# A change to a kernel

A Trainium2 kernel in raw Bass. Each change is traced through the code before it is run; then its result is given, and at the end why.

## The inputs

From the reference program:

~~~python
kernel_name = 'mk_sandwich_d1_jaxref_r8_e04fa8'
_drawn_inputs = setup_inputs
def setup_inputs(seed: int=0):
    np.random.seed(seed)
    _w = jnp.asarray
    def _L0_attn_setup():
        import jax, jax.numpy as jnp
        import numpy as np
        DIM = 256
        HIDDEN = 256
        HEADS = 4
        HD = HIDDEN // HEADS
        EPS = 1e-06
        BATCH = 4
        SEQ = 256
        key = jax.random.key(seed)
        k0, k1, k2, k3 = jax.random.split(key, 4)
        s = 0.02
        x = jax.random.normal(k0, (BATCH, SEQ, DIM), dtype=jnp.float32)
        W_in = jax.random.normal(k1, (HIDDEN, DIM), dtype=jnp.float32) * s
        W_gate = jax.random.normal(k2, (4 * HIDDEN, HIDDEN), dtype=jnp.float32) * s
        b_gate = jnp.zeros((4 * HIDDEN,), dtype=jnp.float32)
        rms_w = jnp.ones((HD,), dtype=jnp.float32)
        W_out = jax.random.normal(k3, (DIM, HIDDEN), dtype=jnp.float32) * s
        return {'x': x, 'W_in': W_in, 'W_gate': W_gate, 'b_gate': b_gate, 'rms_w': rms_w, 'W_out': W_out}
    _L0_attn_in = _L0_attn_setup()
    def _L0_ffn_setup():
        import jax, jax.numpy as jnp
        import numpy as np
        ALPHA = 1.702
        LIMIT = 7.0
        TOP_K = 4
        B, S, H = (1, 128, 256)
        E, D = (16, 256)
        key = jax.random.key(seed)
        ks = jax.random.split(key, 7)
        s = 0.02
        return {'hidden_states': jax.random.normal(ks[0], (B, S, H), dtype=jnp.float32), 'router_weight': jax.random.normal(ks[1], (E, H), dtype=jnp.float32) * s, 'router_bias': jax.random.normal(ks[2], (E,), dtype=jnp.float32) * s, 'gate_up_proj': jax.random.normal(ks[3], (E, H, 2 * D), dtype=jnp.float32) * s, 'gate_up_proj_bias': jax.random.normal(ks[4], (E, 2 * D), dtype=jnp.float32) * s, 'down_proj': jax.random.normal(ks[5], (E, D, H), dtype=jnp.float32) * s, 'down_proj_bias': jax.random.normal(ks[6], (E, H), dtype=jnp.float32) * s}
    _L0_ffn_in = _L0_ffn_setup()
    _d = {'L0_attn_x': _L0_attn_in['x'], 'L0_attn_W_in': _L0_attn_in['W_in'], 'L0_attn_W_gate': _L0_attn_in['W_gate'], 'L0_attn_b_gate': _L0_attn_in['b_gate'], 'L0_attn_rms_w': _L0_attn_in['rms_w'], 'L0_attn_W_out': _L0_attn_in['W_out'], 'L0_ffn_router_weight': _L0_ffn_in['router_weight'], 'L0_ffn_router_bias': _L0_ffn_in['router_bias'], 'L0_ffn_gate_up_proj': _L0_ffn_in['gate_up_proj'], 'L0_ffn_gate_up_proj_bias': _L0_ffn_in['gate_up_proj_bias'], 'L0_ffn_down_proj': _L0_ffn_in['down_proj'], 'L0_ffn_down_proj_bias': _L0_ffn_in['down_proj_bias']}
    _x0 = _d['L0_attn_x']
    _d['L0_attn_x'] = jax.random.normal(jax.random.fold_in(jax.random.key(seed), 1), (16, 256, 256), dtype=_x0.dtype)
    del _x0
    return _d
def setup_inputs(seed=0):
    import zlib
    import numpy as np
    out = dict(_drawn_inputs(seed))
    spreads = {'L0_attn_b_gate': (0.0, 0.1), 'L0_attn_rms_w': (1.0, 0.2)}
    factors = {}
    for name, (base, spread) in spreads.items():
        noise = np.random.default_rng([zlib.crc32(name.encode()), seed]).standard_normal(out[name].shape)
        drawn = base * np.exp(spread * noise) if base else spread * noise
        out[name] = jnp.asarray(drawn.astype(out[name].dtype))
    for name, factor in factors.items():
        out[name] = (out[name] * factor).astype(out[name].dtype)
    return out
~~~

## The kernel

This version passes the check below. Parts that the changes do not touch are left out, as marked.

~~~python
import concourse.bass as bass
from concourse import mybir
from contextlib import ExitStack
import numpy as np
P = 128
BATCH, SEQ, DIM = 16, 256, 256
TOKENS = BATCH * SEQ
HEADS, HD = 4, 64
PAIRS = 2
KT = DIM // P
BLK = 512
BT = BLK // P
NBLK = TOKENS // BLK
NTILE = TOKENS // P
GATES = 4 * DIM
CHUNKS = GATES // P
E, TOPK, FF = 16, 4, 256
ROW = DIM + 2 * E
REGION = TOKENS + P
PAD0 = E * REGION
ZROWS = TOKENS * TOPK
TILES = -(-(ZROWS + E * (P - 1)) // P)
UN = 4
TURNS = -(-TILES // UN)
TILES = TURNS * UN
LIMIT, ALPHA = 7.0, 1.702
LN_EPS, RMS_EPS = 1e-5, 1e-6
MAGIC = float(0x5F3759DF)
PART = 1024
PARTS_GU, PARTS_DN = E * KT * 2 * FF // PART, E * KT * DIM // PART
PARTS = PARTS_GU + PARTS_DN
LATE = 6
EARLY_SPLIT = 6
X_BITS, A_BITS = 11, 9
PER_TURN = 96
C_IDENT, C_HALF, C_IOTA, C_BASE, C_DEST, C_SEL = 0, 128, 130, 146, 162, 178
C_TILE = C_SEL + 8 * P
C_TRI16 = C_TILE + TILES
C_PAD = C_TRI16 + E
C_DUMP = C_PAD + ROW
C_LEN = C_DUMP + UN
B_TRI, B_ONE, B_PICK = 0, 128, 256
B_LEN = B_PICK + E * P
def constants():
    c = np.zeros((P, C_LEN), np.float32)
    p = np.arange(P)
    c[:, C_IDENT:C_IDENT + P] = np.eye(P)
    c[:, C_HALF:C_HALF + 2] = (p[:, None] // HD) == np.arange(2)
    c[:, C_IOTA:C_IOTA + E] = np.arange(E)
    c[:, C_BASE:C_BASE + E] = np.arange(E) * REGION
    c[:, C_DEST:C_DEST + BT * TOPK] = (TOPK * (P * np.arange(BT)[None, :, None] + p[:, None, None])
                                       + np.arange(TOPK)).reshape(P, -1)
    for j in range(BT):
        for q in range(PAIRS):
            for half in range(2):
                lo = C_SEL + (j * PAIRS + q) * P + half * HD
                c[j * HEADS + 2 * q + half, lo:lo + HD] = 1.0
    c[:, C_TILE:C_TILE + TILES] = np.arange(TILES)
    c[:E, C_TRI16:C_TRI16 + E] = np.arange(E)[:, None] <= np.arange(E)
    c[:, C_PAD + DIM:C_PAD + DIM + E] = 2 * ZROWS
    c[:, C_DUMP:C_DUMP + UN] = ZROWS + P * np.arange(UN) + p[:, None]
    b = np.zeros((P, B_LEN), np.float32)
    b[:, B_TRI:B_TRI + P] = p[:, None] < p
    b[:, B_ONE:B_ONE + P] = 1.0
    for e in range(E):
        for part in range(3):
            b[32 * part + e, B_PICK + e * P:B_PICK + (e + 1) * P] = 1.0
    return c, b
class Link:
    def __init__(self, eng, sem):
        self.eng, self.sem, self.n, self.turn = eng, sem, 0, 0
    def __call__(self, ins, apart=False):
        ins.then_inc(self.sem, 1)
        self.n += 1
        self.eng.wait_ge(self.sem, self.n + self.turn)
        if apart:
            self.eng.nop(nofuse=True)
    def send(self, ins):
        ins.then_inc(self.sem, 1)
        self.n += 1
        return self.n + self.turn
    def wait(self, count):
        self.eng.wait_ge(self.sem, count)
    def start(self, i, per):
        self.turn, self.per, self.first = i * per, per, self.n
    def stop(self, turns):
        assert self.n - self.first == self.per, (self.n - self.first, self.per)
        self.n, self.turn = self.first + self.per * turns, 0
def build(nc, x, w_in, w_gate, b_gate, rms_w, w_out, w_router, b_router, w_gu, b_gu, w_dn, b_dn,
# ... lines 90 to 92 left out
    ALU = mybir.AluOpType
    ACT = mybir.ActivationFunctionType
    AX = mybir.AxisListType.X
    ds = bass.ds
    ctx = ExitStack()
    with ctx:
        def sb(name, shape, dt=f32):
            return ctx.enter_context(nc.sbuf_tensor(name, shape, dt))
        def sem(name):
            return ctx.enter_context(nc.semaphore(name))
        routed = nc.dram_tensor("routed", [PAD0 + P, ROW], f32, kind="Internal").ap()
        expert_out = nc.dram_tensor("expert_out", [ZROWS + UN * P, DIM], f32, kind="Internal").ap()
        X = sb("X", [P, NTILE, DIM])
        W = sb("W", [P, (PARTS + 2) * PART])
        K = sb("K", [P, C_LEN])
        KB = sb("KB", [P, B_LEN], bf16)
# ... lines 109 to 111 left out
        Bdn = sb("Bdn", [E, DIM])
        tab_row = sb("tab_row", [1, TILES], i32)
        tab_e = sb("tab_e", [1, TILES], i32)
        tab_pad = sb("tab_pad", [1, E], i32)
        small = sb("small", [P, 1024])
        arena = sb("arena", [P, 12080])
        PS = ctx.enter_context(nc.psum_tensor("PS", [P, 8, 512], f32))
# ... lines 119 to 123 left out
        def cut(n, parts=P):
            lo = at[0]
            at[0] += n
            assert at[0] <= 12080
            return arena[0:parts, lo:lo + n]
# ... lines 129 to 146 left out
        xh, xl, ah, al = [[cut(DIM // 2).bitcast(f16).rearrange("p (k t) -> p k t", k=KT) for _ in range(2)]
                          for _ in range(4)]
        gate = [cut(FF) for _ in range(2)]
        up = [cut(FF) for _ in range(2)]
        sg = [cut(FF) for _ in range(2)]
        glu = [cut(FF) for _ in range(2)]
        act_ = [cut(FF) for _ in range(2)]
# ... lines 154 to 166 left out
        def tiny(n, dt=f32, parts=P):
            lo = sat[0]
            sat[0] += n
            assert sat[0] <= 1024
            v = small[0:parts, lo:lo + n]
            return v if dt == f32 else v.bitcast(dt)
# ... lines 173 to 205 left out
        before = sb("before", [P, E], bf16)
        mstep = sb("mstep", [P, E])
        ended = xT[0:E, 0, 0:TILES]
        rowf = xT[0:1, 1, 0:TILES]
        s_const, s_w, s_moe, s_gate = sem("s_const"), sem("s_w"), sem("s_moe"), sem("s_gate")
        s_late, squared, peak_ready, peak_mm = sem("s_late"), sem("squared"), sem("peak_ready"), sem("peak_mm")
# ... lines 212 to 225 left out
        slot_ready = sem("slot_ready")
        rows_sent = [sem(f"rows_sent{b}") for b in range(2)]
        rows_free = sem("rows_free")
        v_link = sem("v_link")
        cnt_mm, nt_ready, end_mm, cmp_ready = sem("cnt_mm"), sem("nt_ready"), sem("end_mm"), sem("cmp_ready")
        tab_mm, tab_ready, pad_sent = sem("tab_mm"), sem("tab_ready"), sem("pad_sent")
        xg_in = [sem(f"xg_in{u}") for u in range(UN)]
        tr_mm, xh_ready, xl_ready, gu_mm = sem("tr_mm"), sem("xh_ready"), sem("xl_ready"), sem("gu_mm")
        gate_ready, sg_ready, act_ready = sem("gate_ready"), sem("sg_ready"), sem("act_ready")
        aT_mm, ah_ready, al_ready, y2_mm = sem("aT_mm"), sem("ah_ready"), sem("al_ready"), sem("y2_mm")
        y2_ready = sem("y2_ready")
        dst_copied, dst_ready = sem("dst_copied"), sem("dst_ready")
        y_sent = [sem(f"y_sent{u}") for u in range(UN)]
        z_in = [sem(f"z_in{u}") for u in range(4)]
        zs_ready, zs_free = sem("zs_ready"), sem("zs_free")
        zz_ready, zz_free = sem("zz_ready"), sem("zz_free")
        sT_mm, sT_ready = sem("sT_mm"), sem("sT_ready")
        rz_ready, yz_ready, yo_ready = sem("rz_ready"), sem("yz_ready"), sem("yo_ready")
        out_sent, ws_ready = sem("out_sent"), sem("ws_ready")
        block = ctx.enter_context(nc.Block())
        x_v = x.rearrange("(n p) d -> p n d", p=P)
        out_v = out.rearrange("(n p) d -> p n d", p=P)
        def steps(eng, step, link=None, per=0):
            step(0, 0), step(1, 1)
            turns = (NBLK - 3) // 2
            with eng.Fori(0, turns) as i:
                if link:
                    link.start(i, per)
                step(2 * i + 2, 2, i)
                step(2 * i + 3, 3, i)
            if link:
                link.stop(turns)
            for s in range(2 + 2 * turns, NBLK + 2):
                step(s, s)
        def experts(eng, first, n):
            _, values = nc.values_load_multi_w_load_instructions(
                tab_e[0:1, ds(first, n)], engines=[eng], min_val=0, max_val=E - 1,
                skip_runtime_bounds_check_because="the table holds counts, capped at the last expert")
            return values
        def tiles(eng, step, link=None, per=0, name=None):
            def run(first, lo, hi, at, i=None):
                known = experts(name, at, min(hi, TILES) - first) if name else None
                for uj in range(lo, hi):
                    j = uj if i is None else UN * i + uj
                    if name:
                        step(j, uj, i, known[uj - first] if uj - first < len(known) else None,
                             known[uj - 3 - first] if uj - 3 >= first else None)
                    else:
                        step(j, uj, i)
            run(0, 0, UN + 2, 0)
            with eng.Fori(0, TURNS - 2) as i:
                if link:
                    link.start(i, per)
                run(UN - 1, UN + 2, 2 * UN + 2, UN * i + (UN - 1), i)
            if link:
                link.stop(TURNS - 2)
            run(TILES - 5, TILES - 2, TILES + 3, TILES - 5)
        def source(c):
            return W[:, ds((c + 2) * PART, PART)]
        def halves(c, down):
            both = W16[:, ds(c * (2 * PART), 2 * PART)].rearrange("p (e h x) -> p h e x", e=2 if down else 1, h=2)
            return both[:, 0, :, :], both[:, 1, :, :]
        def on(s0, lag):
            return 0 <= s0 - lag < NBLK
        @block.sync
        def _(sp):
            sp.sem_inc(rows_free, 2)
            sp.sem_inc(low_done, 2)
            sp.sem_inc(squared, 1)
            sp.sem_inc(zs_free, 2)
            sp.sem_inc(zz_free, 2)
            sp.sem_inc(y2_ready, 2)
            sp.sem_inc(yz_ready, 2)
            def load_x(b):
                sp.dma_start(X[:, BT * b:BT * (b + 1), :], x_v[:, BT * b:BT * (b + 1), :]).then_inc(s_x[b % 2], 16)
            sp.dma_start(WiT, w_in).then_inc(s_gate, 16)
            sp.dma_start(WgT, w_gate).then_inc(s_gate, 16)
            load_x(0)
            sp.dma_start(K[:, :], cst).then_inc(s_const, 16)
            load_x(1)
            sp.dma_start(KBf, cstb).then_inc(s_const, 16)
            sp.dma_start(WoT, w_out).then_inc(s_w, 16)
            sp.dma_start(WrT, w_router).then_inc(s_w, 16)
            sp.dma_start(bG, b_gate).then_inc(s_w, 16)
            sp.dma_start(rmsw, rms_w).then_inc(s_w, 16)
            sp.dma_start(bR, b_router).then_inc(s_w, 16)
            for b in range(2, NBLK):
                sp.wait_ge(s_x[b % 2], 16 * (b // 2))
                load_x(b)
            sp.dma_start(Bdn[:, :], b_dn).then_inc(s_moe, 16)
            sp.wait_ge(kb_ready, 1)
            def load_weights(lo, hi, done):
                w, first = (w_gu, 0) if lo < PARTS_GU else (w_dn, PARTS_GU)
                sp.dma_start(W[:, (lo + 2) * PART:(hi + 2) * PART],
                             w[:, (lo - first) * PART:(hi - first) * PART]).then_inc(done, 16)
            for c in range(0, PARTS - LATE, 2):
                load_weights(c, c + 2, s_moe)
            sp.wait_ge(bias_zero, 1)
            for part in range(3):
                sp.dma_start(bias_src[32 * part:32 * part + E, :], b_gu).then_inc(bias_in, 16)
            sp.wait_ge(before_ready, NBLK + 1)
            for c in range(PARTS - LATE, PARTS, 2):
                load_weights(c, c + 2, s_late)
            sp.wait_ge(tab_ready, 1)
            pad = K[:, C_PAD:C_PAD + ROW]
            for e in range(E):
                first = sp.value_load(tab_pad[0:1, e:e + 1], min_val=e * REGION, max_val=e * REGION + TOKENS)
                sp.dma_start(routed[ds(first, P), :], pad).then_inc(pad_sent, 16)
            sp.dma_start(routed[PAD0:PAD0 + P, :], pad).then_inc(pad_sent, 16)
            sp.wait_ge(pad_sent, 16 * (E + 1))
            for b in range(2):
                sp.wait_ge(rows_sent[b], 16 * BT * TOPK * NBLK // 2)
            def load_tile(j, u):
                r = sp.value_load(tab_row[0:1, ds(j, 1)], min_val=0, max_val=PAD0)
                sp.dma_start(xg[u], routed[ds(r, P), :]).then_inc(xg_in[u], 16)
# ... lines 341 to 350 left out
            def load_z(n, u):
                sp.dma_start(zin[u], z_v[ds(n, 1), :, :, :].rearrange("n p k d -> (n p) k d")).then_inc(z_in[u], 16)
# ... lines 353 to 360 left out
        def _(pe):
# ... lines 362 to 369 left out
            def transposes_x(t):
                pe.wait_ge(xn_ready, t + 1)
                for k in range(KT):
                    for j in range(BT):
                        last = nc.tensor.transpose(PS[:, k, j * P:(j + 1) * P], xn[:, j, k * P:(k + 1) * P], ident)
                    last.then_inc(xT_mm, 1)
            def gates(t, c, first):
                if c == 0:
                    pe.wait_ge(xT_ready, 2 * t + 2)
                if first or c >= 2:
                    pe.wait_ge(gate_act, 8 * t + (c - 1))
                for k in range(KT):
                    last = mm(PS[:, 2 + c % 2, :], WcT[:, k, c * P:(c + 1) * P], xT[:, k, :],
                              start=(k == 0), stop=(k == KT - 1))
                last.then_inc(gate_mm, 1)
            def mean_square(t):
                pe.wait_ge(csq_ready, t + 1)
                for j in range(BT):
                    for q in range(PAIRS):
                        last = mm(PS[:, 6, HEADS * j + 2 * q:HEADS * j + 2 * q + 2], csq[:, q, j * P:(j + 1) * P],
                                  K[:, C_HALF:C_HALF + 2], start=True, stop=True)
                last.then_inc(ms_mm, 1)
            def rms_transpose(t):
                pe.wait_ge(rms_ready, t + 1)
                nc.tensor.transpose(PS[0:BT * HEADS, 6, P:2 * P], rs[:, BT:BT + BT * HEADS], ident).then_inc(rT_mm, 1)
            def rms_spread(t, later):
                pe.wait_ge(rT_ready, t + 1)
                if later:
                    pe.wait_ge(yn_ready, t)
                for q in range(PAIRS):
                    for j in range(BT):
                        lo = C_SEL + (j * PAIRS + q) * P
                        last = mm(PS[:, 4 + q, j * P:(j + 1) * P], K[0:BT * HEADS, lo:lo + P], rT,
                                  start=True, stop=True)
                last.then_inc(rb_mm, 1)
            def out_product(t):
                pe.wait_ge(h_ready, t + 1)
                for j in range(BT):
                    for q in range(PAIRS):
                        last = mm(PS[:, 4 + j // 2, (j % 2) * DIM:(j % 2 + 1) * DIM], hT[:, q, j * P:(j + 1) * P],
                                  WoT[:, q, :], start=(q == 0), stop=(q == PAIRS - 1))
                last.then_inc(y_mm, 1)
            def transposes_x2(t, rw):
                pe.wait_ge(x2_ready, t + 1)
                for k in range(KT):
                    for j in range(BT):
                        last = nc.tensor.transpose(PS[:, k, j * P:(j + 1) * P], rw[:, j, k * P:(k + 1) * P], ident)
                    last.then_inc(x2T_mm, 1)
            def logits(t):
                pe.wait_ge(x2T_ready, 2 * t + 2)
                for j in range(BT):
                    for k in range(KT):
                        last = mm(PS[:, 7, E * j:E * (j + 1)], x2T[:, k, j * P:(j + 1) * P], WrT[:, k, :],
                                  start=(k == 0), stop=(k == KT - 1))
                last.then_inc(log_mm, 1)
            def ranks(t):
                pe.wait_ge(chosen_ready, t + 1)
                pe.wait_ge(before_ready, t + 1)
                R = PS[:, 7, 256:256 + BT * E].rearrange("p (j e) -> p j e", e=E)
# ... lines 429 to 435 left out
            def peaks(which):
                pe.wait_ge(peak_ready, which + 1)
                nc.tensor.transpose(PS[:, 6, which * P:(which + 1) * P], spread[which], ident).then_inc(peak_mm, 1)
            def step(s, s0, i=None):
# ... lines 440 to 442 left out
                for c in range(CHUNKS):
                    if new:
                        gates(s, c, s0 > 0)
                    if c == 2 and mid:
                        mean_square(s - 1)
                    if c == 3 and mid:
                        rms_transpose(s - 1)
                    if c == 4 and mid:
                        rms_spread(s - 1, s0 > 1)
                    if c == 4 and old:
                        transposes_x2(s - 2, rows[s0 % 2])
                    if c == 5 and old:
                        logits(s - 2)
                    if c == 5 and mid:
                        out_product(s - 1)
                    if c == 6 and old:
                        ranks(s - 2)
                if on(s0, -1):
# ... lines 461 to 463 left out
            pe.wait_ge(wc_copy, 4)
            transposes_x(0)
            pe.wait_ge(kb_ready, 1)
            steps(pe, step)
            pe.wait_ge(before_ready, NBLK + 1)
            mm(PS[0:1, 0, 0:E], KB[:, B_ONE:B_ONE + 1], before[:, :], start=True, stop=True)
            mm(PS[0:E, 1, 0:1], before[:, :], KB[:, B_ONE:B_ONE + 1], start=True, stop=True).then_inc(cnt_mm, 1)
            pe.wait_ge(nt_ready, 1)
            mm(PS[0:E, 2, 0:1], K[0:E, C_TRI16:C_TRI16 + E], nt_col, start=True, stop=True).then_inc(end_mm, 1)
            pe.wait_ge(cmp_ready, 1)
            mm(PS[0:1, 3, 0:TILES], K[0:E, C_TRI16 + E - 1:C_TRI16 + E], ended, start=True, stop=True)
            mm(PS[0:1, 4, 0:TILES], dl_col, ended, start=True, stop=True).then_inc(tab_mm, 1)
            pe.wait_ge(tab_ready, 1)
            peaks(1)
            pe.wait_ge(bias_done, 1)
            pe.wait_ge(low_done, PARTS + 2)
            def tile_transposes(j, uj, i):
                pe.wait_ge(xg_in[uj % UN], 16 * (uj // UN + 1) if i is None else 16 * i + 16 * (uj // UN + 1))
                for k in range(KT):
                    last = nc.tensor.transpose(PS[:, uj % 2, k * P:(k + 1) * P],
                                               xg[uj % UN][:, k * P:(k + 1) * P], ident)
                last.then_inc(tr_mm, 1)
            def gate_up(j, uj, e):
                acc = PS[:, 2 + uj % 2, :]
                mm(acc, KB[:, ds(e * P + B_PICK, P)], bias_gu[:, :], start=True, stop=False)
                pe.wait_ge(xh_ready, j + 1)
                pe.wait_ge(xl_ready, j + 1)
                w = W16[:, ds(e * (2 * PART), 2 * PART)]
                for k in range(KT):
                    hi, lo = [w[:, h * PART + k * 2 * FF:h * PART + (k + 1) * 2 * FF] for h in range(2)]
                    mm(acc, xh[uj % 2][:, k, :], hi, start=False, stop=False)
                    mm(acc, xh[uj % 2][:, k, :], lo, start=False, stop=False)
                    last = mm(acc, xl[uj % 2][:, k, :], hi, start=False, stop=(k == KT - 1))
                last.then_inc(gu_mm, 1)
            def act_transposes(j, uj):
                pe.wait_ge(act_ready, j + 1)
                for k in range(KT):
                    last = nc.tensor.transpose(PS[:, 4 + uj % 2, k * P:(k + 1) * P],
                                               act_[uj % 2][:, k * P:(k + 1) * P], ident)
                last.then_inc(aT_mm, 1)
            def down(j, uj, e):
                pe.wait_ge(y2_ready, j + 1)
                pe.wait_ge(ah_ready, j + 1)
                pe.wait_ge(al_ready, j + 1)
                acc = PS[:, 6 + uj % 2, 0:DIM]
                w = W16[:, ds(e * PART + PARTS_GU * 2 * PART, PART)]
                for k in range(KT):
                    hi, lo = [w[:, h * PART // 2 + k * DIM:h * PART // 2 + (k + 1) * DIM] for h in range(2)]
                    mm(acc, ah[uj % 2][:, k, :], hi, start=(k == 0), stop=False)
                    mm(acc, ah[uj % 2][:, k, :], lo, start=False, stop=False)
                    last = mm(acc, al[uj % 2][:, k, :], hi, start=False, stop=(k == KT - 1))
                last.then_inc(y2_mm, 1)
            def tile_step(j, uj, i, new, old):
                running = i is not None
                if uj == 0:
                    tile_transposes(0, 0, None)
                if uj >= 2 and (running or j - 2 < TILES):
                    act_transposes(j - 2, uj - 2)
                if running or j + 1 < TILES:
                    tile_transposes(j + 1, uj + 1, i)
                if uj >= 3:
                    down(j - 3, uj - 3, old)
                if running or j < TILES:
                    gate_up(j, uj, new)
            tiles(pe, tile_step, name=mybir.EngineType.PE)
            def transpose_weights(g, b):
                pe.wait_ge(ws_ready, g + 1)
                for u in range(BT):
                    last = nc.tensor.transpose(PS[0:E, b, u * P:(u + 1) * P], ws[b][:, u, :], ident)
                last.then_inc(sT_mm, 1)
            def combine(g, b, more=True):
                pe.wait_ge(sT_ready, g + 1)
                pe.wait_ge(yz_ready, g + 1)
                for h in range(2):
                    for u in range(2):
                        mm(PS[:, 2 + 2 * b + h, u * DIM:(u + 1) * DIM], sT[b][:, (2 * h + u) * P:(2 * h + u + 1) * P],
                           Bdn[:, :], start=(u == 0), stop=False)
                if more:
                    transpose_weights(g + 1, 1 - b)
                for h in range(2):
                    pe.wait_ge(zz_ready, 2 * g + (h + 1))
                    mm(PS[:, 2 + 2 * b + h, :], ident, zz[h], start=False, stop=True).then_inc(zz_free, 1)
            transpose_weights(0, 0)
            with pe.Fori(0, NBLK // 2 - 1) as i:
                for b in range(2):
                    combine(2 * i + b, b)
            combine(NBLK - 2, 0)
            combine(NBLK - 1, 1, False)
        @block.scalar
        def _(act):
            def copy(o, i, **kw):
                return nc.scalar.activation(o, i, ACT.Copy, **kw)
            for n in range(2):
                for m in range(KT):
                    act.wait_ge(wc_mm, 2 * n + m + 1)
                    copy(WcT[:, m, n * 512:(n + 1) * 512], PS[:, 2 * n + m, :]).then_inc(wc_copy, 1)
            def evac_x(t):
                for k in range(KT):
                    act.wait_ge(xT_mm, 2 * t + (k + 1))
                    copy(xT[:, k, :], PS[:, k, :]).then_inc(xT_ready, 1)
            def gate_chunk(t, c, s0):
                kind, q = c // 2, c % 2
                if c == 0 and s0 >= 1:
                    act.wait_ge(cell_ready, t)
                if c == 6 and s0 >= 2:
                    act.wait_ge(h_ready, t - 1)
                act.wait_ge(gate_mm, 8 * t + (c + 1))
                nc.scalar.activation((g_c, g_i, g_f, g_o[s0 % 2])[kind][:, q, :], PS[:, 2 + c % 2, :],
                                     ACT.Exp if kind == 1 else ACT.Tanh, bias=bG[:, c:c + 1],
                                     scale=1.0 if kind < 2 else 0.5).then_inc(gate_act, 1)
                if c == 5:
                    act.wait_ge(gate_act, 8 * t + 6)
                    copy(g_f, g_f, bias=0.5, scale=0.5).then_inc(f_ready, 1)
            def norm_x(t):
                for j in range(BT):
                    n = ds(BT * t + j, 1)
                    last = nc.scalar.activation(xn[:, j, :], X[:, n, :].rearrange("p n d -> p (n d)"), ACT.Identity,
                                                bias=mr1[:, n], scale=r1[:, n])
                last.then_inc(xn_ready, 1)
            def norm_x1(t, par):
                act.wait_ge(r3_ready, t + 1)
                act.wait_ge(rows_free, t + 1)
                for j in range(BT):
                    last = nc.scalar.activation(rows[par][:, j, 0:DIM],
                                                X[:, ds(BT * t + j, 1), :].rearrange("p n d -> p (n d)"),
                                                ACT.Identity, bias=mr3[:, j:j + 1], scale=rs[:, j:j + 1])
                last.then_inc(x2_ready, 1)
            def square(t, par, later):
                act.wait_ge(cell_ready, t + 1)
                if later:
                    act.wait_ge(ms_mm, t)
                nc.scalar.activation(csq, cell[par], ACT.Square).then_inc(csq_ready, 1)
            def rms_row(t):
                act.wait_ge(rT_mm, t + 1)
                copy(rT, PS[0:BT * HEADS, 6, P:2 * P]).then_inc(rT_ready, 1)
            def tanh_c(t):
                act.wait_ge(cn_ready, t + 1)
                nc.scalar.activation(cn, cn, ACT.Tanh, scale=rmsw).then_inc(tanh_ready, 1)
            def norm_y(t):
                act.wait_ge(r2_ready, t + 1)
                for j in range(BT):
                    last = nc.scalar.activation(yn[:, j, :], PS[:, 4 + j // 2, (j % 2) * DIM:(j % 2 + 1) * DIM],
                                                ACT.Identity, bias=mr2[:, j:j + 1], scale=r2[:, j:j + 1])
                last.then_inc(yn_ready, 1)
            def evac_x2(t):
                for k in range(KT):
                    act.wait_ge(x2T_mm, 2 * t + (k + 1))
                    copy(x2T[:, k, :], PS[:, k, :]).then_inc(x2T_ready, 1)
            def weights_exp(t):
                act.wait_ge(wdiff, t + 1)
                nc.scalar.activation(wexp, wexp, ACT.Exp).then_inc(wexp_ready, 1)
            def squares(c):
                act.wait_ge(squared, c + 1)
                nc.scalar.activation(junk, source(c), ACT.Square, accum_out=ssq[:, ds(c, 1)]).then_inc(squared, 1)
            def high(c, down):
                act.wait_ge(low_done, c + 1)
                hi, lo = halves(c, down)
                nc.scalar.activation(hi, source(c).rearrange("p (e x) -> p e x", e=2 if down else 1), ACT.Copy,
                                     scale=w_scale[down]).then_inc(high_done, 1)
            def step(s, s0, i=None):
                new, mid, old = on(s0, 0), on(s0, 1), on(s0, 2)
                if s0 == NBLK + 1:
                    act.wait_ge(scale_ready, 1)
                    for c in range(EARLY_SPLIT):
                        high(c, 0)
                for c in range(CHUNKS):
                    if c == 1 and mid:
                        square(s - 1, (s0 - 1) % 2, s0 > 1)
                    if new:
                        gate_chunk(s, c, s0)
                    if i is not None and c in (0, 2, 6, 7):
                        if s0 == 2 and c == 0:
                            act.wait_ge(s_moe, 16 * (1 + (PARTS - LATE) // 2))
                        squares(4 * s + ((0, 2, 6, 7).index(c) - 8))
                    if c == 3 and mid:
                        rms_row(s - 1)
                    if c == 3 and old:
                        norm_x1(s - 2, s0 % 2)
                    if c == 4 and mid:
                        tanh_c(s - 1)
                    if c == 4 and old:
                        evac_x2(s - 2)
                    if c == 5 and on(s0, -1):
                        if s0 == 0:
                            act.wait_ge(r1_ready, 2)
                        norm_x(s + 1)
                    if c == 5 and old:
                        weights_exp(s - 2)
                if on(s0, -1):
                    evac_x(s + 1)
                if mid:
                    norm_y(s - 1)
                if s0 == 6:
                    for c in range(PARTS_GU, PARTS - LATE):
                        squares(c)
            act.wait_ge(r1_ready, 1)
            norm_x(0)
            evac_x(0)
            act.wait_ge(half_b, 1)
            steps(act, step)
            with act.Fori(EARLY_SPLIT, PARTS_GU) as i:
                high(i, 0)
            act.wait_ge(s_late, 16 * LATE // 2)
            for c in range(PARTS - LATE, PARTS):
                squares(c)
            act.wait_ge(scale_ready, 2)
            with act.Fori(PARTS_GU, PARTS) as i:
                high(i, 1)
            def evac_tile(j, uj):
                act.wait_ge(tr_mm, j + 1)
                copy(xh[uj % 2], PS[:, uj % 2, 0:DIM].rearrange("p (k t) -> p k t", k=KT),
                     scale=float(2 ** X_BITS)).then_inc(xh_ready, 1)
            def tile_step(j, uj, i=None):
                running = i is not None
                if uj == 0:
                    evac_tile(0, 0)
                if uj >= 2 and (running or j - 2 < TILES):
                    act.wait_ge(aT_mm, j - 1)
                    copy(ah[uj % 2], PS[:, 4 + uj % 2, 0:FF].rearrange("p (k t) -> p k t", k=KT),
                         scale=act_scale).then_inc(ah_ready, 1)
                if running or j + 1 < TILES:
                    evac_tile(j + 1, uj + 1)
                if uj >= 3:
                    u = (uj - 3) % UN
                    act.wait_ge(dst_ready, j - 2)
                    if uj - 3 >= UN:
                        turn = (uj - 3) // UN
                        act.wait_ge(y_sent[u], 16 * i + 16 * turn if running else 16 * turn)
                    act.wait_ge(y2_mm, j - 2)
                    copy(yb[u], PS[:, 6 + (uj + 1) % 2, 0:DIM], scale=wgt[u]).then_inc(y2_ready, 1)
                if running or j < TILES:
                    act.wait_ge(gate_ready, j + 1)
                    nc.scalar.activation(sg[uj % 2], gate[uj % 2], ACT.Tanh, scale=ALPHA / 2).then_inc(sg_ready, 1)
            tiles(act, tile_step)
            for u in range(UN):
                act.wait_ge(y_sent[u], 16 * TURNS)
            def store(g):
                act.wait_ge(yo_ready, g + 1)
                act.dma_start(out_v[:, ds(BT * g, BT), :], X[:, ds(BT * g, BT), :]).then_inc(out_sent, 16)
            def stage_weights(g, b):
                copy(ws[b], Wd[:, ds(BT * g, BT), :]).then_inc(ws_ready, 1)
            def evac_weights(g, b):
                act.wait_ge(sT_mm, g + 1)
                copy(sT[b], PS[0:E, b, :]).then_inc(sT_ready, 1)
            def group(g, b, first=False, ahead=2):
                if ahead > 0:
                    evac_weights(g + 1, 1 - b)
                if ahead > 1:
                    stage_weights(g + 2, b)
                act.wait_ge(rz_ready, g + 1)
                for u in range(BT):
                    last = nc.scalar.activation(yz[b][:, u, :], PS[:, 2 + 2 * b + u // 2, (u % 2) * DIM:(u % 2 + 1) * DIM],
                                                ACT.Identity, bias=mr2[:, u:u + 1], scale=r2[:, u:u + 1])
                last.then_inc(yz_ready, 1)
                if not first:
                    store(g - 1)
            stage_weights(0, 0)
            stage_weights(1, 1)
            evac_weights(0, 0)
            group(0, 0, True)
            group(1, 1)
            with act.Fori(1, NBLK // 2 - 1) as i:
                group(2 * i, 0)
                group(2 * i + 1, 1)
            group(NBLK - 2, 0, ahead=1)
            group(NBLK - 1, 1, ahead=0)
            store(NBLK - 1)
        @block.gpsimd
        def _(pool):
            def wait(s, n):
                pool.wait_ge(s, n)
                if not isinstance(n, int):
                    pool.nop(nofuse=True)
            def step(s, s0, i=None):
                if on(s0, 2):
                    wait(slot_ready, s - 1)
                    for jk in range(BT * TOPK):
                        idx = slot[s0 % 2][:, jk:jk + 1].bitcast(u32)
                        pool.indirect_dma_start(routed, bass.IndirectOffsetOnAxis(ap=idx, axis=0),
                                                rows[s0 % 2][:, jk // TOPK, :], None).then_inc(rows_sent[s0 % 2], 16)
                    n = 16 * BT * TOPK
                    pool.wait_ge(rows_sent[s0 % 2], n * (s0 // 2) if i is None else n * i + n * (s0 // 2))
                    pool.sem_inc(rows_free, 1)
            steps(pool, step)
            pool.wait_ge(tab_ready, 1)
            def tile_step(j, uj, i, e, _):
                running = i is not None
                if uj >= 2 and (running or j - 2 < TILES):
                    u = (uj - 2) % UN
                    wait(y2_ready, j + 1)
                    pool.indirect_dma_start(expert_out, bass.IndirectOffsetOnAxis(ap=dst[u], axis=0),
                                            yb[u], None).then_inc(y_sent[u], 16)
                if running or j < TILES:
                    u = uj % UN
                    turn = uj // UN
                    if turn:
                        wait(y_sent[u], 16 * i + 16 * turn if running else 16 * turn)
                    wait(xg_in[u], 16 * i + (16 + 16 * turn) if running else 16 + 16 * turn)
                    pool.tensor_copy(wraw[u], xg[u][:, ds(e + (DIM + E), 1)])
                    pool.tensor_copy(dstf[u], xg[u][:, ds(e + DIM, 1)]).then_inc(dst_copied, 1)
# ... lines 764 to 769 left out
            def pair_sums(n, u, i):
                wait(z_in[u], 16 * i + 16)
                if u % 2 == 0:
                    wait(zs_free, 2 * i + (u // 2 + 1))
                pool.tensor_tensor(zs[u // 2][:, u % 2], zin[u][:, 0:2, :], zin[u][:, 2:4, :], ALU.add).then_inc(zs_ready, 1)
# ... lines 775 to 778 left out
        def _(dve):
            v = nc.vector
            L = Link(dve, v_link)
            def newton(w, o, last=None):
                a, b, y, s = na[:, 0:w], nb_[:, 0:w], ny[:, 0:w], nv[:, 0:w]
                L(v.tensor_scalar(a.bitcast(i32), s.bitcast(i32), 1, None, ALU.logical_shift_right))
                L(v.tensor_scalar(y.bitcast(i32), a.bitcast(i32), -1.0, MAGIC, ALU.mult, ALU.add))
                for n in range(3):
                    L(v.tensor_tensor(a, y, y, ALU.mult))
                    L(v.scalar_tensor_tensor(b, a, -0.5, s, ALU.mult, ALU.mult))
                    (last if last and n == 2 else L)(
                        v.scalar_tensor_tensor(y if n < 2 else o, b, 1.5, y, ALU.add, ALU.mult))
            v.memset(bias_src[:, :], 0.0).then_inc(bias_zero, 1)
            v.memset(before[:, :], 0.0).then_inc(before_ready, 1)
            def stats_x(place):
                for j in range(BT):
                    last = v.bn_stats(st2[:, j, :], X[:, ds(place + j, 1), :].rearrange("p n d -> p (n d)"))
                L(last, True)
                for j in range(BT):
                    last = v.bn_aggr(mv2[:, j, :], st2[:, j, :])
                L(last)
                L(v.tensor_copy(mv1[:, ds(place, BT), :], mv2))
            def norms_x(lo, hi):
                L(v.tensor_scalar(nv[:, 0:hi - lo], mv1[:, lo:hi, 1], LN_EPS, None, ALU.add))
                newton(hi - lo, r1[:, lo:hi])
                v.scalar_tensor_tensor(mr1[:, lo:hi], mv1[:, lo:hi, 0], -1.0, r1[:, lo:hi], ALU.mult,
                                       ALU.mult).then_inc(r1_ready, 1)
# ... lines 806 to 823 left out
            def scan(t, par):
                dve.wait_ge(gate_act, 8 * t + 4)
                L(v.tensor_tensor(g_i, g_i, g_c, ALU.mult))
                dve.wait_ge(f_ready, t + 1)
                for q in range(PAIRS):
                    for b in range(BLK // SEQ):
                        w = slice(b * SEQ, (b + 1) * SEQ)
                        last = v.tensor_tensor_scan(cell[par][:, q, w], g_f[:, q, w], g_i[:, q, w], 0.0,
                                                    ALU.mult, ALU.add)
                last.then_inc(cell_ready, 1)
            def stats(src, mv, eps):
                dve.nop(nofuse=True)
                for j in range(BT):
                    last = v.bn_stats(st2[:, j, :], src(j))
                L(last, True)
                for j in range(BT):
                    last = v.bn_aggr(mv[:, j, :], st2[:, j, :])
                L(last)
                L(v.tensor_scalar(nv[:, 0:BT], mv[:, :, 1], eps, None, ALU.add))
            def residual(t):
                Xb = X[:, ds(BT * t, BT), :]
                dve.wait_ge(yn_ready, t + 1)
                L(v.tensor_tensor(Xb, Xb, yn, ALU.add))
                stats(lambda j: X[:, ds(BT * t + j, 1), :].rearrange("p n d -> p (n d)"), mv3, LN_EPS)
# ... lines 848 to 854 left out
                    def done(ins):
                        ins.then_inc(rms_ready, 1)
                        dve.wait_ge(rms_ready, t + 1)
# ... lines 858 to 862 left out
            def y_stats(t):
                dve.wait_ge(y_mm, t + 1)
                stats(lambda j: PS[:, 4 + j // 2, (j % 2) * DIM:(j % 2 + 1) * DIM], mv2, 4 * LN_EPS)
# ... lines 866 to 884 left out
            def scale_cell(t, par):
                dve.wait_ge(rb_mm, t + 1)
                v.tensor_tensor(cn, cell[par], PS[:, 4:6, :], ALU.mult).then_inc(cn_ready, 1)
            def hidden(t, par):
                dve.wait_ge(tanh_ready, t + 1)
                v.scalar_tensor_tensor(hT, g_o[par], 1.0, cn, ALU.add, ALU.mult).then_inc(h_ready, 1)
            JK = [P, BT, TOPK, E]
# ... lines 892 to 910 left out
                def product(src):
                    return L.send(v.tensor_tensor(prod[:, :, :, :], oh[:, :, :, :], src.unsqueeze(3).to_broadcast(JK),
                                                  ALU.mult))
                def total(o):
                    return L.send(v.tensor_reduce(o, prod[:, :, :, :].rearrange("p j k e -> p j e k"), AX, ALU.add))
# ... lines 916 to 948 left out
            def alternate(one, other):
                chains = [one, other]
                while chains:
                    for chain in list(chains):
                        if next(chain, "end") == "end":
                            chains.remove(chain)
# ... lines 955 to 964 left out
                def power(o, sign, exponent):
                    return v.tensor_scalar(o.bitcast(i32), expo, sign * 2.0 ** 23, exponent * 2.0 ** 23, ALU.mult, ALU.add)
# ... lines 967 to 977 left out
            def low(c, down):
                dve.wait_ge(high_done, c + 1)
                dve.nop(nofuse=True)
                hi, lo = halves(c, down)
                v.scalar_tensor_tensor(lo, source(c).rearrange("p (e x) -> p e x", e=2 if down else 1), w_scale[down],
                                       hi, ALU.mult, ALU.subtract).then_inc(low_done, 1)
            def step(s, s0, i=None):
# ... lines 985 to 990 left out
                if old:
                    residual(s - 2)
                if mid or old:
                    block_norms(s - 1, mid, old)
                if s0 == NBLK + 1:
# ... lines 996 to 999 left out
                    hidden(s - 1, pm)
                if old:
                    choose(s - 2, po)
                if mid:
                    y_stats(s - 1)
                alternate(y_norm() if mid else iter(()), row_tails(s - 2, po) if old else iter(()))
                if old:
                    slots(s - 2, po)
            steps(dve, step, L, PER_TURN)
            dve.wait_ge(cnt_mm, 1)
            L(v.tensor_tensor(tab_pad[:, :], PS[0:1, 0, 0:E], K[0:1, C_BASE:C_BASE + E], ALU.add))
            L(v.tensor_scalar(cnt_i, PS[0:E, 1, 0:1], float(P - 1), None, ALU.add))
            L(v.tensor_scalar(cnt_i, cnt_i, 7, None, ALU.logical_shift_right))
            L(v.tensor_copy(nt_col, cnt_i))
            v.tensor_scalar(dl_col, nt_col, -float(P), float(REGION), ALU.mult, ALU.add).then_inc(nt_ready, 1)
            dve.wait_ge(end_mm, 1)
            L(v.tensor_copy(end_col, PS[0:E, 2, 0:1]))
            v.tensor_scalar(ended, K[0:E, C_TILE:C_TILE + TILES], end_col, None, ALU.is_ge).then_inc(cmp_ready, 1)
            dve.wait_ge(tab_mm, 1)
            L(v.scalar_tensor_tensor(rowf, K[0:1, C_TILE:C_TILE + TILES], float(P), PS[0:1, 4, 0:TILES],
                                     ALU.mult, ALU.add))
            L(v.tensor_scalar(tab_row[:, :], rowf, float(PAD0), None, ALU.min))
            v.tensor_scalar(tab_e[:, :], PS[0:1, 3, 0:TILES], float(E - 1), None, ALU.min).then_inc(tab_ready, 1)
            with dve.Fori(EARLY_SPLIT, PARTS_GU) as i:
                low(i, 0)
            rest = cell[0][:, 0, :]
            mid_part = cell[0][:, 1, 0:FF].bitcast(bf16)
            dve.wait_ge(bias_in, 48)
            L(v.tensor_scalar(bias_src[:, :], bias_src[:, :], gu_one, None, ALU.mult))
            L(v.tensor_copy(bias_gu[:, :], bias_src[:, :]))
            L(v.tensor_tensor(rest, bias_src[:, :], bias_gu[:, :], ALU.subtract))
            L(v.tensor_copy(bias_gu[32:64, :], rest[32:64, :]))
            L(v.tensor_copy(mid_part, rest))
            L(v.tensor_tensor(rest, rest, mid_part, ALU.subtract))
            v.tensor_copy(bias_gu[64:96, :], rest[64:96, :]).then_inc(bias_done, 1)
            scales(1)
            with dve.Fori(PARTS_GU, PARTS) as i:
                low(i, 1)
            def x_low(j, uj):
                dve.wait_ge(xh_ready, j + 1)
                v.scalar_tensor_tensor(xl[uj % 2], PS[:, uj % 2, 0:DIM].rearrange("p (k t) -> p k t", k=KT),
                                       float(2 ** X_BITS), xh[uj % 2], ALU.mult, ALU.subtract).then_inc(xl_ready, 1)
            def a_low(j, uj):
                dve.wait_ge(ah_ready, j + 1)
                v.scalar_tensor_tensor(al[uj % 2], PS[:, 4 + uj % 2, 0:FF].rearrange("p (k t) -> p k t", k=KT),
                                       act_scale, ah[uj % 2], ALU.mult, ALU.subtract).then_inc(al_ready, 1)
            def tile_step(j, uj, i=None):
                running = i is not None
                b = uj % 2
                if uj == 0:
                    x_low(0, 0)
                    x_low(1, 1)
                if running or j < TILES:
                    dve.wait_ge(gu_mm, j + 1)
                    v.tensor_scalar(gate[b], PS[:, 2 + b, 0:FF], gu_inv, LIMIT, ALU.mult, ALU.min).then_inc(gate_ready, 1)
                    L.send(v.tensor_scalar(up[b], PS[:, 2 + b, FF:2 * FF], gu_hi, gu_lo, ALU.min, ALU.max))
                if uj >= 1 and (running or j - 1 < TILES):
                    a_low(j - 1, uj - 1)
                if running or j + 2 < TILES:
                    x_low(j + 2, uj + 2)
                if running or j < TILES:
                    dve.wait_ge(sg_ready, j + 1)
                    L(v.scalar_tensor_tensor(glu[b], sg[b], 1.0, gate[b], ALU.add, ALU.mult))
                    v.scalar_tensor_tensor(act_[b], up[b], gu_one, glu[b], ALU.add, ALU.mult).then_inc(act_ready, 1)
            tiles(dve, tile_step, L, 2 * UN)
            def sum_pairs(g, h):
                dve.wait_ge(zs_ready, BT * g + (2 * h + 2))
                dve.nop(nofuse=True)
                dve.wait_ge(zz_free, 2 * g + (h + 1))
                n = L.send(v.tensor_tensor(zz[h], zs[h][:, :, 0, :], zs[h][:, :, 1, :], ALU.add))
                L.wait(n)
                dve.sem_inc(zs_free, 1)
                dve.sem_inc(zz_ready, 1)
            def add_z(g, b):
                Xb = X[:, ds(BT * g, BT), :]
                dve.wait_ge(yz_ready, g + 3)
                v.tensor_tensor(Xb, Xb, yz[b], ALU.add).then_inc(yo_ready, 1)
            def group(g, b, first=False, last=False):
                def rest():
                    if not last:
                        for h in range(2):
                            sum_pairs(g + 1, h)
                            yield
                    if not first:
                        add_z(g - 1, 1 - b)
                dve.wait_ge(zz_free, 2 * g + 4)
                stats(lambda j: PS[:, 2 + 2 * b + j // 2, (j % 2) * DIM:(j % 2 + 1) * DIM], mv2, LN_EPS)
                alternate(y_norm(rz_ready), rest())
            for h in range(2):
                sum_pairs(0, h)
            group(0, 0, first=True)
            with dve.Fori(0, NBLK // 2 - 1) as i:
                L.start(i, 32)
                group(2 * i + 1, 1)
                group(2 * i + 2, 0)
            L.stop(NBLK // 2 - 1)
            group(NBLK - 1, 1, last=True)
            add_z(NBLK - 1, 1)
def kernel(**inputs):
    import concourse.bacc as bacc
    from concourse.bass_utils import run_bass_kernel_spmd
    a = {n: np.asarray(inputs[n]) for n in inputs}
    def tiles_of(w):
        return np.ascontiguousarray(w.reshape(-1, P, w.shape[-1]).transpose(1, 0, 2))
    order = (3, 0, 1, 2)
    wg = a["L0_attn_W_gate"].reshape(PAIRS, 2, 4, HD, DIM)[:, :, order].transpose(2, 0, 1, 3, 4).reshape(GATES, DIM)
    bg = a["L0_attn_b_gate"].reshape(PAIRS, 2, 4, HD)[:, :, order].transpose(2, 0, 1, 3).reshape(CHUNKS, P)
    gu = a["L0_ffn_gate_up_proj"].reshape(E, KT, P, FF, 2).transpose(2, 0, 1, 4, 3)
    dn = a["L0_ffn_down_proj"].reshape(E, KT, P, DIM).transpose(2, 0, 1, 3)
    cst, cstb = constants()
    arrays = {
        "x": np.ascontiguousarray(a["L0_attn_x"].reshape(TOKENS, DIM)),
        "w_in": tiles_of(a["L0_attn_W_in"]),
        "w_gate": tiles_of(wg.T),
        "b_gate": np.ascontiguousarray(bg.T),
        "rms_w": np.ascontiguousarray(np.tile(a["L0_attn_rms_w"], 2).reshape(P, 1)),
        "w_out": tiles_of(a["L0_attn_W_out"].T),
        "w_router": tiles_of(a["L0_ffn_router_weight"].T),
        "b_router": np.ascontiguousarray(np.broadcast_to(a["L0_ffn_router_bias"], (P, E))),
        "w_gu": np.ascontiguousarray(gu).reshape(P, -1),
        "b_gu": np.ascontiguousarray(a["L0_ffn_gate_up_proj_bias"].reshape(E, FF, 2).transpose(0, 2, 1)).reshape(E, 2 * FF),
# ... lines 1121 to 1127 left out
    args = [nc.dram_tensor(n, v.shape, f32, kind="ExternalInput").ap() for n, v in arrays.items()]
    out = nc.dram_tensor("out", [TOKENS, DIM], f32, kind="ExternalOutput").ap()
# ... lines 1130 to 1133 left out
~~~

## The check

Each version is built for the chip and then run in the instruction-level simulator with its race detector on. The run must end, and the outputs must be finite and agree with the reference within bounds. A version can fail by a data race, a semaphore race, a deadlock, NaN or inf, wrong values, a read of memory that it has not written, or a refusal by the build. The simulator fills memory that was never written with NaN and refuses most reads of bytes that still belong to an earlier tile.

## Change 1, to the kernel above

~~~diff
--- before.py
+++ after.py
@@ -20,7 +20,7 @@
 PAD0 = E * REGION
 ZROWS = TOKENS * TOPK
 TILES = -(-(ZROWS + E * (P - 1)) // P)
-UN = 4
+UN = 6
 TURNS = -(-TILES // UN)
 TILES = TURNS * UN
 LIMIT, ALPHA = 7.0, 1.702
@@ -279,7 +279,7 @@
                 run(UN - 1, UN + 2, 2 * UN + 2, UN * i + (UN - 1), i)
             if link:
                 link.stop(TURNS - 2)
-            run(TILES - 5, TILES - 2, TILES + 3, TILES - 5)
+            run(TILES - UN - 1, TILES - UN + 2, TILES + 3, TILES - UN - 1)
         def source(c):
             return W[:, ds((c + 2) * PART, PART)]
         def halves(c, down):
@@ -517,10 +517,10 @@
                 running = i is not None
                 if uj == 0:
                     tile_transposes(0, 0, None)
+                if running or j + 1 < TILES:
+                    tile_transposes(j + 1, uj + 1, i)
                 if uj >= 2 and (running or j - 2 < TILES):
                     act_transposes(j - 2, uj - 2)
-                if running or j + 1 < TILES:
-                    tile_transposes(j + 1, uj + 1, i)
                 if uj >= 3:
                     down(j - 3, uj - 3, old)
                 if running or j < TILES:
@@ -677,12 +677,15 @@
                 running = i is not None
                 if uj == 0:
                     evac_tile(0, 0)
+                if running or j + 1 < TILES:
+                    evac_tile(j + 1, uj + 1)
+                if uj >= 1 and (running or j - 1 < TILES):
+                    act.wait_ge(gate_ready, j)
+                    nc.scalar.activation(sg[(uj + 1) % 2], gate[(uj + 1) % 2], ACT.Tanh, scale=ALPHA / 2).then_inc(sg_ready, 1)
                 if uj >= 2 and (running or j - 2 < TILES):
                     act.wait_ge(aT_mm, j - 1)
                     copy(ah[uj % 2], PS[:, 4 + uj % 2, 0:FF].rearrange("p (k t) -> p k t", k=KT),
                          scale=act_scale).then_inc(ah_ready, 1)
-                if running or j + 1 < TILES:
-                    evac_tile(j + 1, uj + 1)
                 if uj >= 3:
                     u = (uj - 3) % UN
                     act.wait_ge(dst_ready, j - 2)
@@ -691,9 +694,6 @@
                         act.wait_ge(y_sent[u], 16 * i + 16 * turn if running else 16 * turn)
                     act.wait_ge(y2_mm, j - 2)
                     copy(yb[u], PS[:, 6 + (uj + 1) % 2, 0:DIM], scale=wgt[u]).then_inc(y2_ready, 1)
-                if running or j < TILES:
-                    act.wait_ge(gate_ready, j + 1)
-                    nc.scalar.activation(sg[uj % 2], gate[uj % 2], ACT.Tanh, scale=ALPHA / 2).then_inc(sg_ready, 1)
             tiles(act, tile_step)
             for u in range(UN):
                 act.wait_ge(y_sent[u], 16 * TURNS)
@@ -1053,14 +1053,14 @@
                     dve.wait_ge(gu_mm, j + 1)
                     v.tensor_scalar(gate[b], PS[:, 2 + b, 0:FF], gu_inv, LIMIT, ALU.mult, ALU.min).then_inc(gate_ready, 1)
                     L.send(v.tensor_scalar(up[b], PS[:, 2 + b, FF:2 * FF], gu_hi, gu_lo, ALU.min, ALU.max))
-                if uj >= 1 and (running or j - 1 < TILES):
-                    a_low(j - 1, uj - 1)
                 if running or j + 2 < TILES:
                     x_low(j + 2, uj + 2)
                 if running or j < TILES:
                     dve.wait_ge(sg_ready, j + 1)
                     L(v.scalar_tensor_tensor(glu[b], sg[b], 1.0, gate[b], ALU.add, ALU.mult))
                     v.scalar_tensor_tensor(act_[b], up[b], gu_one, glu[b], ALU.add, ALU.mult).then_inc(act_ready, 1)
+                if uj >= 1 and (running or j - 1 < TILES):
+                    a_low(j - 1, uj - 1)
             tiles(dve, tile_step, L, 2 * UN)
             def sum_pairs(g, h):
                 dve.wait_ge(zs_ready, BT * g + (2 * h + 2))
~~~

### Trace

1. The diff, hunk by hunk.
- `UN` 4→6: sizes `xg`, `yb`, `dst`, `wgt`, `xg_in`, `y_sent`, the dump columns and `expert_out`, and alters `TURNS`.
- `tiles` tail: new start values.
- PE: `tile_transposes(j+1)` (banks 0/1) moves ahead of `act_transposes(j-2)` (banks 4/5).
- ACT: `evac_tile(j+1)` moves up; the tanh is now for tile j-1, before the `ah` copy.
- DVE: `a_low(j-1)` moves to the end of the step.

2. Do the ranges still cover every tile? 16384+2032=18416, which gives 144 tiles; `TURNS`=24 and `TILES` stays 144. The prologue runs uj 0..7. The loop has 22 trips, uj 8..13: trip 0 gives j 8..13, trip 10 gives 68..73, trip 21 gives 134..139. The tail runs 140..146. Each j comes once.

3. Expert values: the loop loads 9 from 6i+5, with `first`=5; uj=8 reads `known[3]` (tile 6i+8) and `known[0]` (tile 6i+5). The tail loads 137..143, and uj=140 uses `known[3]` and `known[0]`; uj=146 uses `known[6]`. Every index is right. Parities survive because 6i is even, and uj%6 equals j%6.

4. `link.stop` asserts `per`=12: each running DVE step has one `L.send` and one `L`, six steps, 12. The moved `a_low` uses no link.

5. Does the new order deadlock? At middle step j, PE's `act_transposes(j-2)` needs `act_ready` j-1, from DVE step j-2, which needs `sg(j-2)` from ACT step j-1. ACT step j waits `gate_ready` j, from DVE step j-1 before its own `sg_ready` wait. DVE step j waits `xh_ready` j+3, from the first instruction of ACT step j+1, fed by the first transposes of PE step j+1, which follow `gate_up(j)`. Then `sg_ready` j+1 comes from ACT step j+1. `a_low(j-1)` waits `ah_ready` j, also ACT step j+1, whose transposes need only `act_ready` j from DVE step j-1. `down(j-3)` needs `a_low(j-3)`, DVE step j-2. No edge returns to a later step.

6. First and last steps: ACT step 0 evacuates tiles 0 and 1, enough for DVE's two opening `x_low` calls; ACT step 1 supplies tile 2 and `sg(0)`. At j=144 ACT still does `sg(143)`, totalling 144. `ah(143)` is at 145 and `a_low(143)` in DVE step 144; PE 145 needs only `act_ready` 144, given in DVE step 143. The end drains.

7. Does the earlier `tile_transposes(j+1)` overwrite tile j-1 in its bank? `gate_up(j-1)` waited `xh_ready` j and `xl_ready` j, so both readers are finished. `evac_tile(j+1)` then overwrites `xh` of j-1: `tr_mm` follows `gate_up(j-1)` on PE, and the TensorE page of the Trainium skill states that matmuls complete in program order.

8. Tanh buffers: `(uj+1) % 2` is the parity of j-1. Writing `sg` over tile j-3 waits `gate_ready` j, incremented after `L` awaited `glu(j-3)`. Overwriting `gate` of j-2 follows DVE's `sg_ready` j-1 wait. Both are ordered.

9. Late `a_low(j-1)` overwrites `al` of j-3. DVE had waited `gu_mm` j+1, and `down(j-3)` precedes that matmul. The source bank is next overwritten by `act_transposes(j+1)`, after `down(j-1)` waited `al_ready` j. The ACT and DVE reads of one bank are separated by `ah_ready`. `gate_up(j)` reuses the bank of j-2 after `act_ready` j-1, hence after both reads.

10. Is `yb[5]` unguarded in the loop? At uj=8, uj-3=5 fails `uj - 3 >= UN`, so ACT skips `y_sent`. At trip i it writes tile 6i+5. Pool for that tile ran as uj=11 of trip i-1 and waited `16 * i + 16 * turn` with its own i, that is 16i, before `dst_copied`. ACT waits `dst_ready` for the same tile; the increment itself is among the left-out lines, but its count and name tie it to that tile. The other slots have the direct wait too. Pool's scatter wait `y2_ready` j+1 is 2 initial plus tile j-2.

11. Space: `K` grows 8 bytes per partition; arena and `small` are fixed with asserts. The cuts for `xg`, `yb` and their aliases, and sync's load loop, are left out, so neither their fit nor slot-release waits can be checked. `C_DUMP` is sized and filled by `UN`.

12. No fault follows from the printed lines. The riskiest access is the write of `yb[5]`, closed by `act.wait_ge(dst_ready, j - 2)` through Pool's `y_sent` wait; next is the early transpose, closed by `pe.wait_ge(xl_ready, j + 1)` in `gate_up`. The forecast is a pass, with the unseen arena layout the remaining doubt.

Verdict before the run: it passes the check (chance of passing: 77 in 100).

### Result

The version passed the check.

## Why change 1 passed

A near version deadlocked:

~~~text
DeadlockException: Deadlock detected!
simulate(): machine quiescent with 16 timeline(s) still parked — deadlock:
  Core 0: ACT waits for PE, PE waits for DVE, DVE waits for ACT.
  The program has branches, so an instruction said to be still to come may never run.
  Core 0: ACT is stuck at I-3724 (Activation, kernel.py:555): aT_mm (Sem175) is 138 and must be >= 141. PE I-2375 (Matmult, kernel.py:501) would add 1, but comes 1 instruction after I-2374, where PE is stuck; 3 more instructions would add to it.
[cut]
~~~

From that version to this one (the hunks that bear on the fault; 5 others are left out):

~~~diff
--- before.py
+++ after.py
@@ -280,5 +280,5 @@
             if link:
                 link.stop(TURNS - 2)
-            run(TILES - 5, TILES - 2, TILES + 3, TILES - 5)
+            run(TILES - UN - 1, TILES - UN + 2, TILES + 3, TILES - UN - 1)
         def source(c):
             return W[:, ds((c + 2) * PART, PART)]
~~~

The change could most easily have broken in the tail of `tiles`. With `UN = 6`, `TILES` stays 144 and the loop's last trip ends at tile step 139. The line `run(TILES - UN - 1, TILES - UN + 2, TILES + 3, TILES - UN - 1)` resumes at 140, so every step runs.

The near version kept `TILES - 2` and resumed at 142, so 140 and 141 were skipped. Transposes trail by two, so `act_transposes` had run for tiles 0 to 137: `aT_mm` is 138, as printed. ACT in step 142 executes `act.wait_ge(aT_mm, j - 1)`, which is 141. The PE tail would add four: the message's one plus three more.

The message does not print the other two waits. Likely, if the near version keeps the instruction order of the kernel above, PE sits at `act_ready` 141 in `act_transposes(140)`, and DVE in step 139 at `ah_ready` 139 in `a_low(138)`, whose copy belonged to skipped ACT step 140. That closes the printed ring of ACT, PE and DVE.

In the passing kernel with `UN = 4` the old constants equal the new expressions: its loop ends at 141 and the tail starts at 142. The deciding rule, that every lagged step must run once, comes from the code; the counts come from the message. The reordering hunks are not needed to explain the deadlock.

The trace in hindsight. The forecast was right, and step 2 decided it: the tail runs 140 to 146 and "Each j comes once".

Three side claims are false. Step 5: "No edge returns to a later step"; DVE step j waits on ACT step j+1 through `xh_ready` j+3. Step 6: "PE 145 needs only act_ready 144"; it also runs `down(142)`, waiting for 143 on `y2_ready`, `ah_ready` and `al_ready`. Step 9: "DVE had waited gu_mm j+1"; at j=144 the guard skips that wait, and `ah_ready` 144 orders `a_low(143)` after `down(141)`.

Step 10 rested on a left-out `dst_ready` increment and step 11 left the arena open; the build and the simulated run settle both for the checker, not for the chip.

To carry over. When the unroll factor of a software-pipelined loop changes, compute the last step of the loop's final trip and the first step of the tail, and look for literals that encode the old factor.
